# A change to a kernel

A Trainium2 kernel in Tile. Each change is traced through the code before it is run; then its result is given, and at the end why.

## The inputs

From the reference program:

~~~python
kernel_name = 'mk_xattn_seq_d4_seqx_r4_e0be34'
~~~

The reference program's inputs, by name, type and shape:

~~~text
x: float32 [16, 100, 256]
ctx_1024: float32 [16, 361, 256]
L0_xattn_sa_q_W: float32 [256, 256]
L0_xattn_sa_q_b: float32 [256]
L0_xattn_sa_k_W: float32 [256, 256]
L0_xattn_sa_k_b: float32 [256]
L0_xattn_sa_v_W: float32 [256, 256]
L0_xattn_sa_v_b: float32 [256]
L0_xattn_ca_q_W: float32 [256, 256]
L0_xattn_ca_q_b: float32 [256]
L0_xattn_ca_k_W: float32 [256, 256]
L0_xattn_ca_k_b: float32 [256]
L0_xattn_ca_v_W: float32 [256, 256]
L0_xattn_ca_v_b: float32 [256]
L0_xattn_m_Wq: float32 [16, 16, 256]
L0_xattn_m_bq: float32 [16, 16]
L0_xattn_m_Wk: float32 [16, 16, 256]
L0_xattn_m_bk: float32 [16, 16]
L0_xattn_m_Wv: float32 [16, 16, 256]
L0_xattn_m_bv: float32 [16, 16]
L0_xattn_m_Wo: float32 [256, 256]
L0_xattn_m_bo: float32 [256]
L0_xattn_c_Wq: float32 [16, 16, 256]
L0_xattn_c_bq: float32 [16, 16]
L0_xattn_c_Wk: float32 [16, 16, 256]
L0_xattn_c_bk: float32 [16, 16]
L0_xattn_c_Wv: float32 [16, 16, 256]
L0_xattn_c_bv: float32 [16, 16]
L0_xattn_c_Wo: float32 [256, 256]
L0_xattn_c_bo: float32 [256]
L0_xattn_ff_W1: float32 [1024, 256]
L0_xattn_ff_b1: float32 [1024]
L0_xattn_ff_W2: float32 [256, 1024]
L0_xattn_ff_b2: float32 [256]
L0_xattn_ln1_g: float32 [256]
L0_xattn_ln1_b: float32 [256]
L0_xattn_ln2_g: float32 [256]
L0_xattn_ln2_b: float32 [256]
L0_xattn_ln3_g: float32 [256]
L0_xattn_ln3_b: float32 [256]
L1_xattn_sa_wq: float32 [256, 256]
L1_xattn_sa_wk: float32 [256, 256]
L1_xattn_sa_wv: float32 [256, 256]
L1_xattn_sa_wo: float32 [256, 256]
L1_xattn_samlp_wg: float32 [256, 1024]
L1_xattn_samlp_wu: float32 [256, 1024]
L1_xattn_samlp_wd: float32 [1024, 256]
L1_xattn_ca_wq: float32 [256, 256]
L1_xattn_ca_wk: float32 [256, 256]
L1_xattn_ca_wv: float32 [256, 256]
L1_xattn_ca_wo: float32 [256, 256]
L1_xattn_camlp_wg: float32 [256, 1024]
L1_xattn_camlp_wu: float32 [256, 1024]
L1_xattn_camlp_wd: float32 [1024, 256]
L2_xattn_norm1_scale: float32 [256]
L2_xattn_norm2_scale: float32 [256]
L2_xattn_Wq: float32 [256, 256]
L2_xattn_bq: float32 [256]
L2_xattn_Wk: float32 [256, 256]
L2_xattn_bk: float32 [256]
L2_xattn_Wv: float32 [256, 256]
L2_xattn_bv: float32 [256]
L2_xattn_Wz: float32 [256, 256]
L2_xattn_bz: float32 [256]
L2_xattn_Wgz: float32 [256, 256]
L2_xattn_bgz: float32 [256]
L2_xattn_Wgh: float32 [256, 256]
L2_xattn_bgh: float32 [256]
L2_xattn_Wg1: float32 [256, 64]
L2_xattn_bg1: float32 [64]
L2_xattn_Wg2: float32 [64, 256]
L2_xattn_bg2: float32 [256]
L2_xattn_Wgc1: float32 [256, 64]
L2_xattn_bgc1: float32 [64]
L2_xattn_Wgc2: float32 [64, 256]
L2_xattn_bgc2: float32 [256]
L2_xattn_Awq: float32 [256, 256]
L2_xattn_abq: float32 [256]
L2_xattn_Awk: float32 [256, 256]
L2_xattn_abk: float32 [256]
L2_xattn_Awv: float32 [256, 256]
L2_xattn_abv: float32 [256]
L2_xattn_Awo: float32 [256, 256]
L2_xattn_abo: float32 [256]
L2_xattn_Wf1: float32 [256, 1024]
L2_xattn_bf1: float32 [1024]
L2_xattn_Wf2: float32 [1024, 256]
L2_xattn_bf2: float32 [256]
L3_xattn_trans_W: float32 [512, 256]
L3_xattn_trans_b: float32 [256]
~~~

## The kernel

This version passes the check below. Parts that the changes do not touch are left out, as marked.

~~~python
import math
from contextlib import ExitStack, contextmanager
import concourse.bass as bass
import concourse.tile as tile
from concourse import mybir
from concourse.masks import make_identity
from concourse._compat import with_exitstack
F32 = mybir.dt.float32
F32R = mybir.dt.float32r
BF16 = mybir.dt.bfloat16
AF = mybir.ActivationFunctionType
ALU = mybir.AluOpType
AX = mybir.AxisListType
PSUM = bass.MemoryType.PSUM
DRAM = bass.MemoryType.DRAM
P = 128
NB, S, T, D = 16, 100, 361, 256
TC, NTC = 121, 3
TP = TC * NTC
TE = T + 1
TX = 364
FF = 1024
NG, GB = 4, 4
GT = GB * S
# ... lines 25 to 39 left out
def tile_chain(ctx: ExitStack, tc: tile.TileContext, a: dict, out: bass.AP):
    nc = tc.nc
    ctx.enter_context(tc.manual_schedule(engines={mybir.EngineType.PE}))
    const = ctx.enter_context(tc.tile_pool(name="const", bufs=1))
    small = ctx.enter_context(tc.tile_pool(name="small", bufs=4))
# ... lines 45 to 47 left out
    tmp = ctx.enter_context(tc.tile_pool(name="tmp", bufs=3))
    att = ctx.enter_context(tc.tile_pool(name="att", bufs=2))
    with tc.tile_pool(name="warm", bufs=1, space=PSUM) as wps, tc.tile_pool(name="warm_s", bufs=1) as wsb:
# ... lines 51 to 53 left out
        for _ in range(8):
# ... lines 55 to 57 left out
    def vcol(name, c, rows=P):
        k = VCOL[name] + c
        return vec[:rows, k : k + 1]
    def vspan(name, n, rows=P):
# ... lines 62 to 65 left out
    for g in range(NG):
        xs.append(const.tile([P, 2, GT], F32, name=f"x{g}"))
    def load_x(g):
        nc.sync.dma_start(xs[g], xT[:, :, g * GT : (g + 1) * GT])
    ident = const.tile([P, P], F32, name="ident")
# ... lines 71 to 84 left out
    sel4 = tmp.tile([P, 4], F32, tag="t1", name="sel4")
# ... lines 86 to 100 left out
    pexp = [const.tile([S, 4 * S], F32, name=f"P{i}") for i in range(6)]
# ... lines 102 to 108 left out
    def turn(key, of):
        turns[key] = turns.get(key, -1) + 1
        return of[turns[key] % len(of)]
    def wide(v):
        return bass.AP(tensor=v.tensor, offset=v.offset, ap=[list(v.ap[0]), [64, 8], [48, 2], [1, 16]])
    made = [0]
    class Flow:
# ... lines 116 to 119 left out
        def front(self, key, gen):
            self.q.insert(0, (key, gen))
        def step(self, k=0):
# ... lines 123 to 132 left out
        def fill(self, n=1):
            for _ in range(n):
                k = 0
                while k < len(self.q):
                    if not self.free(k):
                        k += 1
                        continue
                    before = made[0]
                    r = self.step(k)
                    if made[0] != before:
                        break
                    if r and r != "end":
                        k += 1
        def need(self, key):
            while key not in self.got:
                k = next(k for k, (o, _) in enumerate(self.q) if o == key)
                if not self.free(k):
                    k = next(i for i, (o, _) in enumerate(self.q) if o[0] != "kv" and o[1] == key[1])
                self.step(k)
            return self.got.pop(key)
# ... lines 153 to 155 left out
    flow = Flow()
# ... lines 157 to 165 left out
    def look_up(out_, in_, func, among=("ln", "gelu", "gelut", "silu"), **kw):
        if table["set"] not in (among if func == AF.Exp else SETS) or func not in SETS[table["set"]][1]:
            table["set"] = next(n for n in among if func in SETS[n][1])
            load = nc.scalar.preload_act_table_set(SETS[table["set"]][0]).ins
            for i in table["used"][-16:]:
                tc.add_manual_dep(load, i.name, NOSYNC, reason="table")
            table["load"], table["used"] = load, []
        with tc.issue_after(table["load"]):
            table["used"].append(nc.scalar.activation(out_, in_, func, **kw).ins)
    NPT = 6
    def clear_pads():
        for t in pexp:
            nc.gpsimd.memset(t[:, T:TP], 0.0)
    REST = "rest"
    def mm(dst, ps):
        made[0] += 1
        n = len(ps)
        for i, (l, r) in enumerate(ps):
            nc.tensor.matmul(dst, lhsT=l, rhs=r, start=i == 0, stop=i == n - 1)
    def mm3(dst, ps, first=True, last=True):
# ... lines 186 to 190 left out
        for i, (l, r) in enumerate(ms):
# ... lines 192 to 194 left out
    def split(hi, lo, src, fast=False):
        nc.vector.tensor_copy(hi, src)
        if fast:
            nc.vector.tensor_tensor(lo, src, hi, ALU.subtract)
        else:
            nc.gpsimd.tensor_tensor(lo, src, hi, ALU.subtract)
    def split_ps(hi, lo, src, bias=None, scale=None):
        if bias is not None:
            nc.scalar.activation(hi, src, AF.Identity, bias=bias)
            nc.vector.scalar_tensor_tensor(lo, src, bias, hi, ALU.add, ALU.subtract)
        else:
# ... lines 206 to 211 stand in the diff
        t = pair()
        for c in range(2):
            split(t[:, 0, c, :], t[:, 1, c, :], x[:, c, :], fast or c == 0)
        return t
    def gcols(t):
        return lambda k: part(t, k, slice(None))
    flip = [0]
    def unit_tile(wp):
        return wp.tile([P, 2, 2, D], F32R, tag="w", name="w")
    def stage_tile(n):
        return stage.tile([P, 2, TX], F32, tag="raw", name="raw")[:, :, :n]
    def load_raw(view):
        raw = stage_tile(D)
        nc.sync.dma_start(raw, view.rearrange("(c p) n -> p c n", p=P))
        return raw
    def unit(wp, view, scale=None, t=None):
        raw = load_raw(view)
        t = unit_tile(wp) if t is None else t
        flip[0] ^= 1
        s = 1.0 if scale is None else scale
        if flip[0]:
            nc.scalar.activation(t[:, 0], raw, AF.Copy, scale=s)
        elif scale is None:
            nc.vector.tensor_copy(t[:, 0], raw)
        else:
            nc.vector.tensor_scalar(t[:, 0], raw, s, None, ALU.mult)
        if scale is None:
            nc.gpsimd.tensor_tensor(t[:, 1], raw, t[:, 0], ALU.subtract)
        else:
            nc.vector.scalar_tensor_tensor(t[:, 1], raw, s, t[:, 0], ALU.mult, ALU.subtract)
# ... lines 242 to 244 left out
    def units_down(wp, name, scale=None):
# ... lines 246 to 248 left out
    def fuse(ps, t, left, right, n=D, at=0, scale=None):
        for ci in range(2):
            b = ps.tile([P, 512], F32, tag="mm", name="fuse_ps")
            mm(b[:, :n], [(left[:, k, ci * P : (ci + 1) * P], right[:, k, :n]) for k in range(2)])
            split_ps(t[:, 0, ci, at : at + n], t[:, 1, ci, at : at + n], b[:, :n], scale=scale)
    def fuse_bias(ps, dst, w, v, add, chunks, rows=P, at=0):
        b = ps.tile([P, 512], F32, tag="mm", name="fuseb_ps")
# ... lines 256 to 258 left out
    def linear(ps, w, x, to, tag="mm"):
# ... lines 260 to 280 left out
        for _ in gen:
# ... lines 282 to 288 left out
        v = ps.tile([P, 512], F32, tag="mm", name="var_ps")
        mm(v[:, :GT], [(ones, sq[:, 0, :])])
        r = tmp.tile([P, GT], F32, tag="t1", name="rstd")
        look_up(r, v[:, :GT], AF.Ln, bias=eps)
        look_up(r, r, AF.Exp, scale=-0.5)
        yield
        return r, sq
    def layernorm(ps, x, gname, bname):
        xa = tmp.tile([P, GT], F32, tag="t1", name="xa")
        nc.vector.tensor_tensor(xa, x[:, 0, :], x[:, 1, :], ALU.add)
        yield REST
        m = ps.tile([P, 512], F32, tag="mm", name="mean_ps")
        mm(m[:, :GT], [(ones, xa)])
        xc = tmp.tile([P, 2, GT], F32, tag="t3", name="xc")
        for c in range(2):
            nc.vector.tensor_tensor(xc[:, c, :], x[:, c, :], m[:, :GT], ALU.subtract)
        yield
        rstd, _ = yield from rstd_of(ps, xc, eps5)
        for c in range(2):
            nc.vector.scalar_tensor_tensor(xc[:, c, :], xc[:, c, :], vcol(gname, c), rstd, ALU.mult, ALU.mult)
            nc.gpsimd.tensor_scalar(x[:, c, :], xc[:, c, :], vcol(bname, c), None, ALU.add)
            yield
    def rmsnorm(ps, x, sname):
        rstd, n = yield from rstd_of(ps, x, eps6)
        t = pair()
        for c in range(2):
            nc.vector.scalar_tensor_tensor(n[:, c, :], x[:, c, :], vcol(sname, c), rstd, ALU.mult, ALU.mult)
            split(t[:, 0, c, :], t[:, 1, c, :], n[:, c, :], fast=c == 0)
        yield
        return t
    def to_dram(src, n, tag):
        dr = dram.tile([2, D, n], F32, tag=tag, name=tag)
        nc.sync.dma_start(
            dr.rearrange("l (c p) t -> p (l c) t", p=P), src[:, :, :, :n].rearrange("p a b t -> p (a b) t").bitcast(F32)
        )
        return dr
# ... lines 325 to 331 stand in the diff
    def project_two(ps, w, x, bias):
        t = twos[0].tile([P, 2, 2, 2, GT], F32R, tag="two", name="two")
        def to(c, b):
            f = tmp.tile([P, GT], F32, tag="t1", name="f2")
            nc.scalar.activation(f, b, AF.Identity, bias=bias(c))
# ... lines 337 to 343 stand in the diff
        e = D // nh
        rs = small.tile([S, nh, 1], F32, tag="rs", name="rs")
        nc.vector.reciprocal(rs[:, :, 0], sums[:, :nh])
        rx = att.tile([S, nh, e], F32, tag="rx", name="rx")
        (nc.vector if nh == 8 else nc.gpsimd).tensor_copy(rx, rs.to_broadcast([S, nh, e]))
        rf = rx.rearrange("p h e -> p (h e)")
        for _ in range(rests):
            yield REST
        tp = ps.tile([P, 512], F32, tag="mm", name="rT_ps")
        made[0] += 1
        for c in range(2):
            nc.tensor.transpose(tp[:, c * S : (c + 1) * S], rf[:, c * P : (c + 1) * P], ident[:S, :S])
# ... lines 356 to 368 stand in the diff
        return [list(range(4 * u, 4 * u + 4)) for u in range(nh // 4)]
    def place(h, nh):
        if nh == 16:
            c, i, j = h // 8, h % 2, (h % 8) // 2
            return c, slice(32 * j, 32 * j + 32), slice(32 * h, 32 * h + 32), i == 0, i == 1
# ... lines 374 to 380 stand in the diff
            return
# ... lines 382 to 411 stand in the diff
                if bl == 0:
                    q[g] = flow.need(("q", g))
                    q[g, "o"] = pair(name="oP")
                    if g + 1 < NG:
                        flow.put(("q", g + 1), pro(g + 1))
                    elif after is not None:
                        after()
                kv[b] = flow.need(("kv", b))
# ... lines 420 to 470 stand in the diff
        for b in range(NB):
            raw = stage_tile(TX)
# ... lines 473 to 479 stand in the diff
        cx = att.tile([P, 2, 2, TX], F32R, tag="cx", name="cx")
        nc.sync.dma_start(
            cx.bitcast(F32), cparts[b].rearrange("l (c p) t -> p l c t", p=P)
        )
        return cx
    def context_kv(ps, b, wk, wv, kbias, nh, free):
        cx = load_context(b)
        yield REST
        t = pair("kc", att, "kc")
# ... lines 489 to 495 stand in the diff
        va = turn("va", vals) if nh == 16 else turn("va4", vals4)
        for c in range(NTC):
            q = ps.tile([P, 512], F32, tag="mm", name="v_ps")
# ... lines 499 to 505 stand in the diff
                yield
        return t, va
    PRODUCTS = ((0, 0), (0, 1), (1, 0))
    def score(e):
        def run(q, bl, k, hs, scs):
            sl = slice(bl * S, (bl + 1) * S)
            by_chunk = {}
            for h, sc in zip(hs, scs):
                by_chunk.setdefault(h * e // P, []).append((h, sc))
            for c, some in by_chunk.items():
                for n, (lq, lk) in enumerate(PRODUCTS):
                    for h, sc in some:
                        at = h * e % P
                        if e == 16:
                            r = slice(at // 32 * 32, at // 32 * 32 + 32)
                            lhs = q[r, lq, c, h % 2, sl]
                        else:
                            r = slice(at, at + e)
                            lhs = q[r, lq, c, sl]
                        nc.tensor.matmul(sc[:S, :TE], lhsT=lhs, rhs=k[r, lk, c, :TE], start=n == 0, stop=n == 2)
        return run
    def self_phase(ps, nh, pro, w, score, epi, mask=None, beside=None, after=None, started=False):
        banks = [[2 * j, 2 * j + 1, 2 * j + 8, 2 * j + 9] for j in range(4)] if nh == 16 else [[0, 2], [1, 3]]
        ng = len(banks) // 2
        m = len(banks[0])
        seq = [(b, u) for b in range(NB) for u in range(ng)]
        N = len(seq)
        q, outs, va, piece, pts = {}, {}, {}, {}, {}
        def soft(n):
            b, u = seq[n]
            g, bl = b // GB, b % GB
            if u == 0:
                if bl == 0:
                    q[g] = flow.need(("q", g))
                    q[g, "o"] = pair(name="oP")
                    if g + 1 < NG:
                        flow.front(("q", g + 1), pro(g + 1))
                    elif after is not None:
                        after()
            scs = [ps.tile([P, 512], F32, tag="sc", name="sc") for _ in range(2)]
            if mask is not None:
                for sc in scs:
                    nc.tensor.matmul(
                        sc[:S, : m * S], lhsT=identr, rhs=mask.rearrange("p a s -> p (a s)"), start=True, stop=False
                    )
            score(q[g], bl, u, scs)
            for j, sc in enumerate(scs):
                hs = banks[2 * u + j]
                s3 = sc[:S, : m * S].rearrange("p (a s) -> p a s", a=m)
                nm = small.tile([S, 4], F32, tag="nm", name="nm", bufs=6)
                nc.vector.tensor_reduce(nm[:, :m], s3, AX.X, ALU.max, negate=True)
                pts[n, j] = pt = turn("P", pexp)
                if turn("whole", (0, 0, 1)):
                    nc.vector.tensor_tensor(
                        pt[:, : m * S].rearrange("p (a s) -> p a s", a=m), s3,
                        nm[:, :m].unsqueeze(2).to_broadcast([S, m, S]), ALU.add,
                    )
                    look_up(pt[:, : m * S], pt[:, : m * S], AF.Exp)
                else:
                    for i in range(m):
                        look_up(
                            pt[:, i * S : (i + 1) * S], sc[:S, i * S : (i + 1) * S], AF.Exp, bias=nm[:, i : i + 1]
                        )
        def turned(n, j):
            b, u = seq[n]
            pt = pts.pop((n, j))
            tp = ps.tile([P, 512], F32, tag="tp", name="pT_ps")
# ... lines 573 to 579 stand in the diff
            g, bl = b // GB, b % GB
            o = ps.tile([P, 512], F32, tag="o", name="o_ps")
            units = head_units(nh)
            half = len(units) // 2 or 1
            for us in (units[:half], units[half:]):
                for hs in us:
                    values(o, hs, nh, va[b], S, lambda k, i: piece[b, hs[i]], 1)
                for hs in us:
                    for h in hs:
                        c, r, cols, new, end = place(h, nh)
                        nc.tensor.matmul(
                            o[r, (2 + c) * S : (3 + c) * S], lhsT=cnt16[h % 2] if nh == 16 else cnt64,
# ... lines 592 to 607 stand in the diff
            else:
# ... lines 609 to 629 stand in the diff
        nj = FF // D
        flow.front(("x", 0), pro(0))
        acc = {}
        def down(g, j, hp):
            if j == 0:
                acc[g] = [ps.tile([P, 512], F32, tag="tp", name="down_ps") for _ in range(2)]
            for c in range(2):
                mm3(
                    acc[g][c][:, :GT], [(wcols(w2[j], kk, c), part(hp, kk, slice(None))) for kk in range(2)],
                    first=j == 0, last=j == nj - 1,
                )
            if j == nj - 1:
                x = xs[g]
                for c, b in enumerate(acc.pop(g)):
                    if b2 is None:
                        nc.vector.tensor_tensor(x[:, c, :], b[:, :GT], x[:, c, :], ALU.add)
                    else:
                        nc.vector.scalar_tensor_tensor(
                            x[:, c, :], b[:, :GT], vcol(b2, c), x[:, c, :], ALU.add, ALU.add
                        )
                if done is not None:
                    done(g)
        before = None
        for g in range(NG):
            X = flow.need(("x", g))
            if g + 1 < NG:
                flow.put(("x", g + 1), pro(g + 1))
            for j in range(nj):
                hp = pair(name="hp")
                for kk in range(2):
                    h = tmp.tile([P, GT], F32, tag="t1", name="hid")
# ... lines 661 to 672 left out
            b = ps.tile([P, 512], F32, tag="sc", name="up_ps")
# ... lines 674 to 680 left out
                b = ps.tile([P, 512], F32, tag="sc", name="up_ps")
# ... lines 682 to 686 left out
    class Ps:
        wide = True
        two = False
        def __init__(self):
            self.p = {
                t: ctx.enter_context(tc.tile_pool(name=f"ps_{t}", bufs=n, space=PSUM))
                for t, n in (("sc", 4), ("sx", 1), ("tp", 1), ("mm", 1), ("o", 1))
            }
        def tile(self, shape, dt, tag, name):
            if tag == "tp" and self.wide:
                tag = turn("tp", ("tp", "sx"))
            if tag == "mm" and self.two:
                tag = turn("mm", ("mm", "o"))
            return self.p[tag].tile(shape, dt, tag=tag, name=name)
    ps = Ps()
    st_lw = ExitStack()
    with ExitStack() as st:
# ... lines 704 to 706 left out
        twos.append(st_first.enter_context(tc.tile_pool(name="twos", bufs=2)))
# ... lines 708 to 710 left out
        def attention0(pre, m, at, w, bs, raws):
            for i, x in enumerate("qkv"):
                raw, nxt = next(raws), next(raws)
# ... lines 714 to 722 left out
            raw = next(raws)
# ... lines 724 to 746 left out
        def pro_s0(g):
            X = split_x(xs[g])
# ... lines 749 to 751 left out
        def score0(q, bl, u, scs):
            _, q, k = q
            sl = slice(bl * S, (bl + 1) * S)
# ... lines 755 to 767 left out
        def pro_c0(g):
            X = split_x(xs[g])
            yield REST
            return (yield from project_two(ps, wc["q"], gcols(X), bc["q"]))
        def epi_c0(g, oP):
            yield REST
            yield from out_residual(ps, wc["o"], oP, xs[g], bc["o"])
            yield from layernorm(ps, xs[g], "ln2_g", "ln2_b")
        def beside():
# ... lines 777 to 781 left out
            for _ in range(8):
# ... lines 783 to 786 left out
        ps.two = True
        for n in (0, 0, 2, 1):
            next(first)
            next(first)
            flow.fill(n)
        flow.fill()
        ps.two = False
        opened = []
        def kv_c0(b, free):
            return context_kv(ps, b, wc["k"], wc["v"], bc["k"], 16, free)
        def first_c0():
            flow.put(("q", 0), pro_c0(0))
# ... lines 799 to 808 stand in the diff
        w2 = units_down(wx, "L0_ff_W2T")
        wu = units_up(wp, "L1_samlp_wu")
        def attention1(pre):
            return [unit(lw, a[f"L1_{pre}_w{x}"], 0.125 if x == "q" else None) for x in "qkvo"]
        def pro_s1(g):
            yield from layernorm(ps, xs[g], "ln3_g", "ln3_b")
            X = split_x(xs[g])
            yield REST
            q = yield from project(ps, wq, gcols(X), pool=(lq, "lq"))
            k = yield from project(ps, wk, gcols(X))
            return X, q, k
        def epi1(w):
            def epi(g, oP):
                yield REST
                yield from out_residual(ps, w, oP, xs[g], None)
            return epi
        wq, wk, wv, wo = attention1("sa")
        ff_phase(
            ps, split_gen, gelu_up(ps, AF.Gelu, w1, "ff_b1"), w2, "ff_b2",
            after=lambda: flow.put(("q", 0), pro_s1(0)),
        )
        def score1(Xqk, bl, u, scs):
            _, q, k = Xqk
            sl = slice(bl * S, (bl + 1) * S)
            for c in range(2):
                for n, (lq, lk) in enumerate(PRODUCTS):
                    for j, sc in enumerate(scs):
                        r = slice(64 * j, 64 * j + 64)
                        nc.tensor.matmul(
# ... lines 838 to 846 stand in the diff
            yield REST
            return (yield from project(ps, wq1, gcols(X), pool=(lq, "lq")))
        def kv_c1(b, free):
            return context_kv(ps, b, wk1, wv1, None, 4, free)
        def first_c1():
            flow.put(("q", 0), pro_c1(0))
            flow.put(("kv", 0), kv_c1(0, lambda: True))
        ff_phase(ps, split_gen, swiglu_up(ps, wg, wu), wd, None, after=first_c1)
# ... lines 855 to 861 stand in the diff
        half2 = sw[:, 9:13]
        made2 = {}
        def prepare2():
            wz, wzz, wqh, wv1 = (unit_tile(lw) for _ in range(4))
            small_w = pair("lq", lq, "small_w").rearrange("p l k t -> p (l k t)")
            wg1 = small_w[:, : 4 * P].rearrange("p (l k n) -> p l k n", l=2, k=2)
            wg2 = small_w[:, 4 * P : 8 * P].rearrange("p (l n) -> p l n", l=2)
            made2.update(wz=wz, wzz=wzz, wqh=wqh, wv1=wv1, wg1=wg1, wg2=wg2)
            for i, (wn, w1n, bn, b1n) in enumerate((("WzT", "Wg1", "bz", "bg1"), ("WkT", "Wgc1", "bk", "bgc1"))):
                raw = load_raw(a[f"L2_{wn}"])
# ... lines 872 to 876 left out
                fuse(ps, wg1, raw, nxt, 64, 64 * i)
                fuse_bias(ps, bg1, nxt, lambda k: vcol(bn, k), vspan(b1n, 1)[64 * i : 64 * i + 64], 1, 64, 64 * i)
                yield
                if i == 0:
                    fuse(ps, wzz, raw, wgz)
                    fuse_bias(ps, bgz, wgz, lambda k: vcol("bz", k), vspan("bgz", 2), 2)
                    nc.vector.tensor_tensor(bgz, bgz, vspan("bgh", 2), ALU.add)
                    yield
            unit(None, a["L2_Wz"], 0.5, wz)
            nc.vector.tensor_scalar(bz, vspan("bz", 2), 0.5, None, ALU.mult)
            g2raw = stage_tile(D)[:, 0, :]
            nc.sync.dma_start(g2raw[:64], a["L2_Wg2"])
            nc.sync.dma_start(g2raw[64:], a["L2_Wgc2"])
            split(wg2[:, 0, :], wg2[:, 1, :], g2raw)
            nc.vector.tensor_scalar(half2[:, 0:2], vspan("bg2", 2), 0.5, None, ALU.mult)
            nc.vector.tensor_scalar(half2[:, 2:4], vspan("bgc2", 2), 0.5, None, ALU.mult)
            yield REST
            raw, nxt = load_raw(a["L2_WqT"]), load_raw(a["L2_Awq"])
# ... lines 895 to 912 left out
    with ExitStack() as st2:
        l2 = st2.enter_context(tc.tile_pool(name="l2", bufs=1, reuse_waits="tile"))
        zt = l2.tile([P, 2, NB, S], F32, name="zt")
        gt = l2.tile([P, 2, NB, S], F32, name="gt")
        ht = l2.tile([P, 2, NB, S], F32, name="ht")
# ... lines 918 to 923 left out
        def prep(g):
            xg = gcols(Xs[g])
            b = ps.tile([P, 512], F32, tag="mm", name="g1_ps")
            mm3(b[:, :GT], [(part(wg1, k, slice(None)), xg(k)) for k in range(2)])
            h = tmp.tile([P, GT], F32, tag="t1", name="gh")
# ... lines 929 to 936 left out
            yield from linear(
                ps, wzz, xg,
                lambda c, b: nc.vector.tensor_scalar(grp(ht, c, g), b, bgz[:, c : c + 1], None, ALU.add), "sc",
            )
            for c in range(2):
                cs = slice(c * P, (c + 1) * P)
                bs = [ps.tile([P, 512], F32, tag="sc", name="g2_ps") for _ in range(2)]
                for n, (lw_, lh) in enumerate(PRODUCTS):
                    for i in range(2):
                        r = slice(64 * i, 64 * i + 64)
                        nc.tensor.matmul(
                            bs[i][:, :GT], lhsT=wg2[r, lw_, cs], rhs=hp[r, lh, :], start=n == 0, stop=n == 2
# ... lines 949 to 951 left out
                for i in range(2):
                    t = tmp.tile([P, GT], F32, tag="t1", name="th")
                    look_up(t, bs[i][:, :GT], AF.Tanh, bias=half2[:, 2 * i + c : 2 * i + c + 1], scale=0.5)
                    ts.append(t)
                nc.vector.tensor_scalar(ts[1], ts[1], 1.0, 0.25, ALU.add, ALU.mult)
                nc.vector.scalar_tensor_tensor(ts[0], ts[0], 1.0, ts[1], ALU.add, ALU.mult)
                nc.vector.tensor_scalar(ts[0], ts[0], 1e-6, 1.0 - 1e-6, ALU.max, ALU.min)
                nc.vector.tensor_scalar(grp(gt, c, g), ts[0], 0.5, None, ALU.add)
                yield
        while any(o[0] == "n" for o, _ in flow.q):
            flow.fill()
        Xs += [flow.need(("n", g)) for g in range(NG)]
        for g in range(NG):
            flow.put(("p", g), prep(g))
        flow.drain()
        for g in range(NG):
# ... lines 968 to 994 stand in the diff
                nc.gpsimd.tensor_tensor(ht[:, :, :, t], th, db, ALU.add)
                yield
        steps = scan()
        def step():
            with tc.high_priority():
                next(steps, None)
        with ExitStack() as st:
            wp = st.enter_context(tc.tile_pool(name="wb", bufs=3, reuse_waits="tile"))
            step()
            awk, awv, awo = (unit(wp, a[f"L2_Aw{x}"]) for x in "kvo")
            def pro_c2(g):
# ... lines 1006 to 1008 left out
                )
            def kv_c2(b, free):
                return context_kv(ps, b, awk, awv, lambda c: vcol("abk", c), 8, free)
            flow.put(("q", 0), pro_c2(0))
            flow.put(("kv", 0), kv_c2(0, lambda: True))
            for n in range(9):
                flow.fill()
                if n % 2:
                    step()
            def epi2(g, oP):
# ... lines 1019 to 1025 stand in the diff
        ps.wide, ps.two = True, True
        wp = st2.enter_context(tc.tile_pool(name="wc", bufs=10, reuse_waits="tile"))
        ctp = st2.enter_context(tc.tile_pool(name="ctp", bufs=2, reuse_waits="tile"))
        w1, w2 = units_up(wp, "L2_Wf1"), units_down(wp, "L2_Wf2")
        for _ in steps:
            pass
        for g in range(NG):
            for c in range(2):
                nc.vector.tensor_tensor(xs[g][:, c, :], xs[g][:, c, :], grp(ht, c, g), ALU.add)
        ff_phase(
            ps, lambda g: rmsnorm(ps, xs[g], "norm2_scale"), gelu_up(ps, AF.Gelu_apprx_tanh, w1, "bf1"), w2, "bf2"
        )
        wt = [unit(wp, a["L3_W"][i * D : (i + 1) * D, :]) for i in range(2)]
        outT = out.rearrange("(c p) t -> p c t", p=P)
        X3, ti3, sc3, pt3, pT3 = {}, {}, {}, {}, {}
        def soft3(b):
            g, bl = b // GB, b % GB
            if b == 0:
                X3[0] = split_x(xs[0])
            if bl == 0:
                ti3[g] = pair(name="ti")
            cx = load_context(b)
            sl = slice(bl * S, (bl + 1) * S)
            sc = ps.tile([P, 512], F32, tag="sc", name="sc")
            mm3(sc[:S, :TE], [(part(X3[g], k, sl), part(cx, k, slice(0, TE))) for k in range(2)])
            nm = small.tile([S, 4], F32, tag="nm", name="nm", bufs=6)
            nc.vector.tensor_reduce(nm[:, 0:1], sc[:S, :T], AX.X, ALU.max, negate=True)
            pt = pt3[b] = turn("P", pexp)
            look_up(pt[:, :T], sc[:S, :T], AF.Exp, ("exp",), bias=nm[:, 0:1], accum_out=nm[:, 1:2])
            nc.vector.reciprocal(nm[:, 2:3], nm[:, 1:2])
            nc.vector.tensor_scalar(pt[:, :T], pt[:, :T], nm[:, 2:3], None, ALU.mult)
        def turned3(b):
            pt = pt3.pop(b)
            tp = ps.tile([P, 512], F32, tag="tp", name="pT_ps")
            for c in range(NTC):
                nc.tensor.transpose(tp[:TC, c * S : (c + 1) * S], pt[:, c * TC : (c + 1) * TC], ident[:S, :S])
            pT = pT3[b] = att.tile([P, 4 * S], F32, tag="pT", name="pT", bufs=NPT)
            evac(pT[:TC, : NTC * S], tp[:TC, : NTC * S], True)
        def weigh3(b):
            g, bl = b // GB, b % GB
            sl = slice(bl * S, (bl + 1) * S)
            ct = ctp.tile([TC, NTC, D], F32, tag="ct", name="ct")
            nc.sync.dma_start(ct, a["ctxp"][b].rearrange("(c p) d -> p c d", p=TC))
            pT = pT3.pop(b)
# ... lines 1070 to 1079 left out
        def last(g):
            X, ti = X3.pop(g), ti3.pop(g)
# ... lines 1082 to 1084 left out
                b = ps.tile([P, 512], F32, tag="mm", name="y_ps")
# ... lines 1086 to 1094 left out
        ps.two = False
# ... lines 1096 to 1164 left out
~~~

## The check

Each version is built for the chip and then run in the instruction-level simulator with its race detector on. The run must end, and the outputs must be finite and agree with the reference within bounds. A version can fail by a data race, a semaphore race, a deadlock, NaN or inf, wrong values, a read of memory that it has not written, or a refusal by the build. The simulator fills memory that was never written with NaN and refuses most reads of bytes that still belong to an earlier tile. Tile gives a tile its slot at its first write; tiles of one tag take their slots in the order in which the code first writes them, while other ready work may be reordered; a deadlock over slots is found when the kernel is built. The race detector takes semaphore waits and drains, with what follows from them, as order. Queue order serves between TensorE's matmuls and transposes, except in the row-tile case below; on another engine it does not order a compute instruction's write after an earlier compute instruction's read, whatever the distance. It also counts as data races, when nothing orders them, two engines on one PSUM bank and 32-partition quadrant, reads included; two matmuls from different row tiles of one tiling mode into one bank and quadrant; and two Pool instructions in which different Q7 cores both read or both write the same 16 partitions, the cores being counted from each operand's start partition. A wait on an engine's compute instruction covers its earlier compute instructions. Most reads of SBUF or PSUM bytes last written under another tensor's name are refused, padding included.

## Change 1, to the kernel above

~~~diff
--- before.py
+++ after.py
@@ -206,6 +206,14 @@
             s = 1.0 if scale is None else scale
             nc.scalar.activation(hi, src, AF.Copy, scale=s)
             nc.vector.scalar_tensor_tensor(lo, src, s, hi, ALU.mult, ALU.subtract)
+    def split_by(hi, lo, src, bias=None, scale=None):
+        f = tmp.tile([P, GT], F32, tag="t1", name="f1")[:, : src.shape[-1]]
+        if bias is not None:
+            nc.scalar.activation(f, src, AF.Identity, bias=bias)
+        else:
+            nc.scalar.activation(f, src, AF.Copy, scale=1.0 if scale is None else scale)
+        nc.gpsimd.tensor_copy(hi, f)
+        nc.gpsimd.tensor_tensor(lo, f, hi, ALU.subtract)
     def pair(tag="xp", pool=None, name="xp"):
         return (pool or pairs).tile([P, 2, 2, GT], F32R, tag=tag, name=name)
     def split_x(x, fast=True):
@@ -325,7 +333,7 @@
     def project(ps, w, x, bias=None, pool=None):
         t = pair(pool[1], pool[0], "lq") if pool else pair("kc", att, "kc")
         yield from linear(
-            ps, w, x, lambda c, b: split_ps(t[:, 0, c, :], t[:, 1, c, :], b, None if bias is None else bias(c))
+            ps, w, x, lambda c, b: split_by(t[:, 0, c, :], t[:, 1, c, :], b, None if bias is None else bias(c))
         )
         return t
     twos = []
@@ -337,7 +345,11 @@
             for i in range(2):
                 m = parity[:, i : i + 1]
                 nc.vector.tensor_scalar(t[:, 0, c, i, :], f, m, None, ALU.mult)
-                nc.vector.scalar_tensor_tensor(t[:, 1, c, i, :], f, m, t[:, 0, c, i, :], ALU.mult, ALU.subtract)
+                if i == 0:
+                    nc.vector.scalar_tensor_tensor(t[:, 1, c, i, :], f, m, t[:, 0, c, i, :], ALU.mult, ALU.subtract)
+                else:
+                    nc.gpsimd.tensor_scalar(f, f, m, None, ALU.mult)
+                    nc.gpsimd.tensor_tensor(t[:, 1, c, i, :], f, t[:, 0, c, i, :], ALU.subtract)
         yield from linear(ps, w, x, to)
         return t
     def recips(ps, sums, nh, rests):
@@ -356,13 +368,10 @@
         rT = att.tile([P, 2 * S], F32, tag="rT", name="rT")
         nc.scalar.copy(rT, tp[:, : 2 * S])
         return rT
-    def normalise(o, rT, oP, bl):
-        of = att.tile([P, 2, S], F32, tag="of", name="of")
-        nc.vector.tensor_tensor(
-            of, o[:, : 2 * S].rearrange("p (c s) -> p c s", c=2), rT.rearrange("p (c s) -> p c s", c=2), ALU.mult
-        )
+    def split_o(of, oP, bl):
         sl = slice(bl * S, (bl + 1) * S)
-        split(oP[:, 0, :, sl], oP[:, 1, :, sl], of)
+        nc.gpsimd.tensor_copy(oP[:, 0, :, sl], of)
+        nc.gpsimd.tensor_tensor(oP[:, 1, :, sl], of, oP[:, 0, :, sl], ALU.subtract)
     def head_units(nh):
         if nh == 16:
             return [[8 * c + i + 2 * j for j in range(4)] for c in range(2) for i in range(2)]
@@ -374,7 +383,7 @@
         e = D // nh
         c, j = h * e // P, (h * e) % P
         return c, slice(j, j + e), slice(h * e, (h + 1) * e), True, True
-    def values(o, hs, nh, va, rows, pT, n):
+    def values(o, hs, nh, va, rows, pT, n, alone=False):
         if nh == 4 and len(hs) == 4:
             for u in range(2):
                 values(o, hs[2 * u : 2 * u + 2], nh, va, rows, lambda k, i: pT(k, 2 * u + i), n)
@@ -382,30 +391,30 @@
         for k in range(n):
             for i, h in enumerate(hs):
                 c, r, cols, new, end = place(h, nh)
+                at = 0 if alone else c * S
                 nc.tensor.matmul(
-                    o[r, c * S : (c + 1) * S], lhsT=va[:rows, k, cols], rhs=pT(k, i),
-                    start=new and k == 0, stop=end and k == n - 1,
+                    o[r, at : at + S], lhsT=va[:rows, k, cols], rhs=pT(k, i),
+                    start=(new or alone) and k == 0, stop=(end or alone) and k == n - 1,
                 )
     def evac(dst, src, act):
         if act:
             nc.scalar.copy(dst, src)
         else:
             nc.vector.tensor_copy(dst, src)
-    def cross_phase(ps, nh, pro, load_kv, score, epi, act_of, after=None, started=False, beat=None, fills=(1, 1), **sets):
+    def cross_phase(ps, nh, pro, load_kv, score, epi, plan, after=None, started=False, beat=None, strict=False, **sets):
         clear_pads()
         units = head_units(nh)
         nu = nh // 4
         seq = [(b, u) for b in range(NB) for u in range(nu)]
         N = len(seq)
-        kv, q, outs, pts, pTs, total = {}, {}, {}, {}, {}, {}
+        kv, q, of, pts, pTs, total, scs, nms = {}, {}, {}, {}, {}, {}, {}, {}
         done = [-1]
-        beat = beat or (lambda: None)
         def kv_of(b):
             flow.front(("kv", b), load_kv(b, lambda: nh != 16 or done[0] >= b - 2))
         if not started:
             flow.put(("q", 0), pro(0))
             kv_of(0)
-        def soft(n):
+        def scores(n):
             b, u = seq[n]
             g, bl = b // GB, b % GB
             if u == 0:
@@ -420,51 +429,87 @@
                 if b + 1 < NB:
                     kv_of(b + 1)
                 total[b] = small.tile([S, 16], F32, tag="sums", name="sums")
-            scs = [ps.tile([P, 512], F32, tag="sc", name="sc") for _ in range(4)]
-            score(q[g], bl, kv[b][0], units[u], scs)
-            for i, (h, sc) in enumerate(zip(units[u], scs)):
-                nm = small.tile([S, 1], F32, tag="nm1", name="nm1", bufs=6)
-                nc.vector.tensor_reduce(nm, sc[:S, :T], AX.X, ALU.max, negate=True)
-                pts[n, i] = pt = turn("P", pexp)
-                look_up(pt[:, :T], sc[:S, :T], AF.Exp, **sets, bias=nm, accum_out=total[b][:, h : h + 1])
-            if u == nu - 1:
-                flow.front(("r", f"b{b}"), recips(ps, total.pop(b), nh, sum(fills)))
-        def turned(n, two):
+            scs[n] = [ps.tile([P, 512], F32, tag="sc", name="sc") for _ in range(4)]
+            score(q[g], bl, kv[b][0], units[u], scs[n])
+        def high(n, i):
+            nms[n, i] = nm = small.tile([S, 1], F32, tag="nm1", name="nm1", bufs=6)
+            nc.vector.tensor_reduce(nm, scs[n][i][:S, :T], AX.X, ALU.max, negate=True)
+        def soft(n, i):
+            b, u = seq[n]
+            h = units[u][i]
+            pts[n, i] = pt = turn("P", pexp)
+            look_up(
+                pt[:, :T], scs[n][i][:S, :T], AF.Exp, **sets, bias=nms.pop((n, i)), accum_out=total[b][:, h : h + 1]
+            )
+            if i == 3:
+                scs.pop(n)
+                if u == nu - 1:
+                    flow.front(("r", f"b{b}"), recips(ps, total.pop(b), nh, plan.count("m")))
+        def turned(n, two, acts):
+            tps = []
             for i in two:
                 pt = pts.pop((n, i))
                 tp = ps.tile([P, 512], F32, tag="tp", name="pT_ps")
                 for c in range(NTC):
                     nc.tensor.transpose(tp[:TC, c * S : (c + 1) * S], pt[:, c * TC : (c + 1) * TC], ident[:S, :S])
+                tps.append(tp)
+            for i, tp, act in zip(two, tps, acts):
                 pTs[n, i] = pT = att.tile([P, 4 * S], F32, tag="pT", name="pT", bufs=NPT)
-                evac(pT[:TC, : NTC * S], tp[:TC, : NTC * S], turn("ev", act_of))
+                evac(pT[:TC, : NTC * S], tp[:TC, : NTC * S], act)
         def weigh(n):
             b, u = seq[n]
+            g, bl = b // GB, b % GB
             if u == 0:
-                outs[b] = ps.tile([P, 512], F32, tag="o", name="o_ps")
-            values(
-                outs[b], units[u], nh, kv[b][1], TC, lambda k, i: pTs[n, i][:TC, k * S : (k + 1) * S], NTC
-            )
+                of[b] = att.tile([P, 2, S], F32, tag="of", name="of")
+            o = ps.tile([P, 512], F32, tag="o", name="o_ps")
+            values(o, units[u], nh, kv[b][1], TC, lambda k, i: pTs[n, i][:TC, k * S : (k + 1) * S], NTC, nh > 4)
+            if nh == 4:
+                nc.vector.tensor_copy(of[b], o[:, : 2 * S].rearrange("p (c s) -> p c s", c=2))
+            elif nh == 16 and u % 2:
+                nc.vector.tensor_tensor(of[b][:, u // 2], o[:, :S], of[b][:, u // 2], ALU.add)
+            else:
+                nc.vector.tensor_copy(of[b][:, u // 2 if nh == 16 else u], o[:, :S])
+            for i in range(4):
+                pTs.pop((n, i))
             if u == nu - 1:
-                g, bl = b // GB, b % GB
-                normalise(outs.pop(b), flow.need(("r", f"b{b}")), q[g, "o"], bl)
+                rT = flow.need(("r", f"b{b}"))
+                f = of.pop(b)
+                nc.gpsimd.tensor_tensor(f, f, rT.rearrange("p (c s) -> p c s", c=2), ALU.mult)
+                split_o(f, q[g, "o"], bl)
                 kv.pop(b)
                 done[0] = b
                 if bl == GB - 1:
                     flow.put(("e", g), epi(g, q[g, "o"]))
-        for n in range(N + 2):
-            if n < N:
-                soft(n)
-            if n >= 2:
-                weigh(n - 2)
-            if 1 <= n <= N:
-                turned(n - 1, (2, 3))
-            beat()
-            flow.fill(fills[0])
-            beat()
-            flow.fill(fills[1])
-            if n < N:
-                turned(n, (0, 1))
-            beat()
+        guard = ExitStack()
+        if strict:
+            guard.enter_context(
+                tc.manual_schedule(engines={mybir.EngineType.DVE, mybir.EngineType.Activation})
+            )
+        with guard:
+            for n in range(N + 2):
+                if n < N:
+                    scores(n)
+                    high(n, 0)
+                    high(n, 1)
+                    soft(n, 0)
+                if n >= 2:
+                    weigh(n - 2)
+                if n < N:
+                    high(n, 2)
+                    soft(n, 1)
+                for k, what in enumerate(plan):
+                    if what == "b" and 1 <= n <= N:
+                        turned(n - 1, (2, 3), (0, nh != 16))
+                    if k == 0 and n < N:
+                        high(n, 3)
+                        soft(n, 2)
+                        soft(n, 3)
+                    if what == "a" and n < N:
+                        turned(n, (0, 1), (0, 1))
+                    if what == "m":
+                        flow.fill()
+                    if what == "s":
+                        beat()
     cparts = []
     def split_context():
         view = a["ctxT"].rearrange("(c p) t -> p c t", p=P)
@@ -473,7 +518,7 @@
             nc.sync.dma_start(raw, view[:, :, b * TX : (b + 1) * TX])
             yield
             cx = att.tile([P, 2, 2, TX], F32R, tag="cx", name="cx")
-            nc.vector.tensor_copy(cx[:, 0], raw)
+            nc.gpsimd.tensor_copy(cx[:, 0], raw)
             nc.gpsimd.tensor_tensor(cx[:, 1], raw, cx[:, 0], ALU.subtract)
             cparts.append(to_dram(cx, TX, f"cx{b}"))
     def load_context(b):
@@ -489,7 +534,7 @@
         for c in range(2):
             q = ps.tile([P, 512], F32, tag="mm", name="k_ps")
             mm3(q[:, :TE], [(wcols(wk, k, c), part(cx, k, slice(0, TE))) for k in range(2)])
-            split_ps(t[:, 0, c, :TE], t[:, 1, c, :TE], q[:, :TE], None if kbias is None else kbias(c))
+            split_by(t[:, 0, c, :TE], t[:, 1, c, :TE], q[:, :TE], None if kbias is None else kbias(c))
             yield
         while not free():
             yield REST
@@ -499,7 +544,7 @@
             sl = slice(c * TC, (c + 1) * TC)
             mm3(q[:TC, :D], [(part(cx, k, sl), part(wv, k, slice(0, D))) for k in range(2)])
             if nh == 16:
-                evac(wide(va[:, c, :]), q[:TC, :D].rearrange("p (a i e) -> p a i e", i=2, e=16), c != 0)
+                evac(wide(va[:, c, :]), q[:TC, :D].rearrange("p (a i e) -> p a i e", i=2, e=16), False)
             else:
                 evac(va[:, c, :D], q[:TC, :D], c != 0)
             if c + 1 < NTC:
@@ -573,7 +618,7 @@
             for i in range(m):
                 nc.tensor.transpose(tp[:S, i * S : (i + 1) * S], pt[:, i * S : (i + 1) * S], ident[:S, :S])
             pT = att.tile([P, 4 * S], F32, tag="pT", name="pT", bufs=NPT)
-            evac(pT[:S, : m * S], tp[:S, : m * S], turn("ev", (0, 1)))
+            evac(pT[:S, : m * S], tp[:S, : m * S], True)
             for i, h in enumerate(banks[2 * u + j]):
                 piece[b, h] = pT[:S, i * S : (i + 1) * S]
         def weigh(b):
@@ -592,16 +637,18 @@
                             rhs=piece.pop((b, h)), start=new, stop=end,
                         )
             va.pop(b)
-            r = att.tile([P, 2 * S], F32, tag="rT", name="rT")
-            nc.vector.reciprocal(r, o[:, 2 * S : 4 * S])
-            normalise(o, r, q[g, "o"], bl)
+            r = att.tile([P, 2, S], F32, tag="rT", name="rT")
+            nc.vector.reciprocal(r, o[:, 2 * S : 4 * S].rearrange("p (c s) -> p c s", c=2))
+            of = att.tile([P, 2, S], F32, tag="of", name="of")
+            nc.vector.tensor_tensor(of, o[:, : 2 * S].rearrange("p (c s) -> p c s", c=2), r, ALU.mult)
+            split_o(of, q[g, "o"], bl)
             if bl == GB - 1:
                 flow.put(("e", g), epi(g, q[g, "o"]))
         def self_v(b):
             X, bl = q[b // GB][0], b % GB
             sl = slice(bl * S, (bl + 1) * S)
             v = va[b] = turn("va", vals)
-            p = ps.tile([P, 512], F32, tag="mm", name="v_ps")
+            p = ps.tile([P, 512], F32, tag="sc", name="v_ps")
             mm3(p[:S, :D], [(part(X, k, sl), part(w["v"], k, slice(0, D))) for k in range(2)])
             if nh == 16:
                 evac(wide(v[:S, 0, :]), p[:S, :D].rearrange("p (a i e) -> p a i e", i=2, e=16), True)
@@ -609,21 +656,21 @@
                 evac(v[:S, 0, :D], p[:S, :D], True)
         if not started:
             flow.put(("q", 0), pro(0))
-        for n in range(N + 2):
+        for n in range(N + 1):
             if n < N:
                 soft(n)
-            if 1 <= n <= N:
-                turned(n - 1, 0)
-            flow.fill()
-            if 1 <= n <= N:
-                turned(n - 1, 1)
-            if n >= 2 and seq[n - 2][1] == ng - 1:
-                weigh(seq[n - 2][0])
+            if n >= 1 and seq[n - 1][1] == ng - 1:
+                weigh(seq[n - 1][0])
             if n < N and seq[n][1] == ng - 1:
                 self_v(seq[n][0])
             if beside is not None and n % 2 == 0:
                 next(beside, None)
             flow.fill()
+            if ng == 1 or n % 2 == 0:
+                flow.fill()
+            if n < N:
+                turned(n, 0)
+                turned(n, 1)
     def hidden_split(hp, kk, h):
         split(hp[:, 0, kk, :], hp[:, 1, kk, :], h, fast=kk == 0)
     def ff_phase(ps, pro, up, w2, b2, after=None, done=None):
@@ -799,10 +846,10 @@
             flow.put(("kv", 0), kv_c0(0, lambda: opened))
         self_phase(ps, 16, pro_s0, w, score0, epi_s0, mask, beside=beside(), after=first_c0, started=True)
         opened.append(True)
+        ps.two = True
         w1 = units_up(wp, "L0_ff_W1T")
-        cross_phase(ps, 16, pro_c0, kv_c0, score(16), epi_c0, (0, 1), started=True)
+        cross_phase(ps, 16, pro_c0, kv_c0, score(16), epi_c0, "bmam", started=True, strict=True)
         st_first.close()
-        ps.two = True
         wx = st.enter_context(tc.tile_pool(name="wx", bufs=4, reuse_waits="tile"))
         lw = st_lw.enter_context(tc.tile_pool(name="lw", bufs=4, side="right", reuse_waits="tile"))
         lq = st_lw.enter_context(tc.tile_pool(name="lq", bufs=2, side="right", reuse_waits="tile"))
@@ -838,9 +885,11 @@
                             sc[:S, c * S : (c + 1) * S], lhsT=q[r, lq, c, sl], rhs=k[r, lk, c, sl],
                             start=n == 0, stop=n == 2,
                         )
+        ps.two = False
         wg = units_up(wp, "L1_samlp_wg")
         wd = units_down(wx, "L1_samlp_wd")
         self_phase(ps, 4, pro_s1, {"v": wv}, score1, epi1(wo), started=True)
+        ps.two = True
         wq1, wk1, wv1, wo1 = attention1("ca")
         def pro_c1(g):
             X = split_x(xs[g])
@@ -855,7 +904,7 @@
         wg1, wu1 = units_up(wp, "L1_camlp_wg"), units_up(wp, "L1_camlp_wu")
         wd1 = units_down(wx, "L1_camlp_wd")
         cross_phase(
-            ps, 4, pro_c1, kv_c1, score(64), epi1(wo1), (0, 1), started=True, fills=(3, 4)
+            ps, 4, pro_c1, kv_c1, score(64), epi1(wo1), "bmmmammmm", started=True
         )
         sw = const.tile([P, 16], F32, name="sw")
         bqh, bg1, bo2, bgz, bz = sw[:, 0:2], sw[:, 2:3], sw[:, 3:5], sw[:, 5:7], sw[:, 7:9]
@@ -968,27 +1017,30 @@
             flow.got.pop(("p", g))
         ps.wide, ps.two = False, False
         wgh = load_raw(a["L2_Wgh"])
+        WIDE = 6
         def scan():
             th = small.tile([P, 2, NB], F32, tag="th", name="th", bufs=2)
             look_up(th, ht[:, :, :, 0], AF.Tanh, ("exp",), scale=0.5)
             nc.vector.scalar_tensor_tensor(ht[:, :, :, 0], th, 1.0, zt[:, :, :, 0], ALU.add, ALU.mult)
             yield
             for t in range(1, S):
+                n = min(t, WIDE)
                 b = ps.tile([P, 512], F32, tag="sx", name="h_ps")
-                u = b[:, : 2 * NB].rearrange("p (c b) -> p c b", c=2)
-                nc.tensor.matmul(u, lhsT=ident, rhs=ht[:, :, :, t], start=True, stop=False)
+                v = b[:, : 2 * NB * n].rearrange("p (c b t) -> p c b t", c=2, t=n)
                 h = ht[:, :, :, t - 1]
                 for c in range(2):
                     for k in range(2):
                         nc.tensor.matmul(
-                            u[:, c], lhsT=wgh[:, k, c * P : (c + 1) * P], rhs=ht[:, k, :, t - 1],
-                            start=False, stop=c == 1 and k == 1,
+                            v[:, c], lhsT=wgh[:, k, c * P : (c + 1) * P], rhs=ht[:, k, :, t - n : t],
+                            start=k == 0, stop=k == 1,
                         )
                 da = small.tile([P, 2, NB], F32, tag="da", name="da", bufs=2)
                 nc.vector.scalar_tensor_tensor(da, h, -0.5, zt[:, :, :, t], ALU.mult, ALU.add)
                 db = small.tile([P, 2, NB], F32, tag="db", name="db", bufs=2)
                 nc.gpsimd.tensor_tensor(db, h, gt[:, :, :, t], ALU.mult)
                 nc.gpsimd.tensor_tensor(db, db, zt[:, :, :, t], ALU.add)
+                u = small.tile([P, 2, NB], F32, tag="u", name="u", bufs=2)
+                nc.vector.tensor_tensor(u, v[:, :, :, n - 1], ht[:, :, :, t], ALU.add)
                 th = small.tile([P, 2, NB], F32, tag="th", name="th", bufs=2)
                 look_up(th, u, AF.Tanh, ("exp",), scale=0.5)
                 nc.gpsimd.tensor_tensor(th, th, da, ALU.mult)
@@ -1019,7 +1071,7 @@
                 yield REST
                 yield from out_residual(ps, awo, oP, xs[g], None)
             cross_phase(
-                ps, 8, pro_c2, kv_c2, score(32), epi2, (1, 0), started=True, beat=step, fills=(2, 2), among=("exp",)
+                ps, 8, pro_c2, kv_c2, score(32), epi2, "bsmmasmms", started=True, beat=step, among=("exp",)
             )
             flow.drain()
         st_lw.close()
~~~

### Trace

1. The hunks in order.
 - `split_by`: new; tmp tag "t1", ACT then two Pool ops.
 - `project`, `context_kv`: use it, into "kc"/"lq".
 - `project_two`: parity 1 goes to Pool, with f scaled in place.
 - `normalise` becomes `split_o` on Pool.
 - `values`: gains `alone`, output at column 0.
 - `cross_phase`: split into scores/high/soft/turned/weigh under a `plan`; one "o" tile per unit, sums in SBUF tag "of"; `strict` fixes DVE and ACT order.
 - `split_context`: copy moves to Pool. `v_ps` evacuation moves to DVE for nh 16.
 - `self_phase`: lag drops from two to one; `v_ps` moves to "sc".
 - `ps.two` toggles and call arguments change.
 - `scan`: WIDE=6 matmul into "sx", the ident matmul is dropped, new small tag "u".

2. `split_by`: does f cover the source? f is [P,400]. `context_kv` passes `q[:, :TE]`, 362 columns, and `project` fills `t[:, 0, c, :]`, 400 columns. ACT reads PSUM, and Pool sees only SBUF, which respects the rule in the Trainium skill's PSUM page that GpSimd cannot touch PSUM. hi is written by Pool and read by Pool, both from partition 0, so each core keeps its own 16 partitions. Closed.

3. t1 has 3 slots and gains a transient user. Could held tiles exhaust them? `layernorm` holds xa over one yield, then r over several; xa's last reader, the mean matmul, is traced before r is created. f lives entirely inside one generator step, and its last reader is traced in that step. One epilogue holds one, and a second reached through REST holds another, leaving one for f. Lines 260 to 280 and 661 to 672 are left out, so further holders cannot be counted. The printed lines show no excess.

4. `project_two`, i==1: DVE reads f for `t[:, 0, c, 1, :]`, and only then does Pool write `f*m`. Tile orders the write after the DVE reads. lo = f*m − hi, the same value as before. m is a [P,1] scalar, a form already used on Pool with `vcol`. Sound.

5. `values` with `alone`. For nh=16, units are [0,2,4,6], [1,3,5,7], [8,10,12,14], [9,11,13,15]. `place` gives r = 32j for j = 0..3, so one unit writes all 128 partitions at columns 0:100. start is True at k=0 on each quadrant. Groups interleave over k but in different quadrants, and the PSUM page says those are independent. u=0 copies to `of[:,0]`, u=1 adds; u=2 copies to `of[:,1]`, u=3 adds. The value matrix for each head fills 32 columns, half of them for the other parity, so the sum restores the former accumulation. For nh=8, c equals u, and each unit copies to `of[:,u]`. For nh=4 the recursion omits `alone`, which is False there, so columns 0:200 fill and one copy takes both. Every byte of "of" is written before Pool multiplies by rT.

6. pexp rotation, six tiles. n=0 uses P0..P3. At n=1, soft 0 and 1 take P4 and P5; then `turned(0,(2,3))` reads P2, P3; then soft 2 and 3 take P0, P1, which `turned(0,(0,1))` read at n=0. n=2 takes P2, P3 after their reads. At n=N only `turned(N-1,(2,3))` remains, and n=N+1 weighs N-1. "b" stands first in every plan, so the order holds throughout. Pads 361:363 are cleared by `clear_pads` after self-attention wrote 400 columns; Tile orders that memset.

7. pT, six slots: at trip n+1, `weigh(n-1)` is traced first, then pieces 2,3 of n, then 0,1 of n+1. Live count is 4+2 = 6, an exact fit. `weigh(n)` then frees four before the next two. No circular wait.

8. `turned` now transposes both tp tiles before either evacuation. With `ps.wide` True, consecutive tiles alternate "tp" and "sx", one bank each, so strict DVE and ACT do not meet a reused bank. In L2 `wide` is False, so both use the one "tp" slot. Does the second transpose wait forever? It waits for the first tile's evacuation, which is traced later but runs on DVE, not on PE. That copy needs only the first transposes and a pT slot freed by an earlier `weigh`. L2 passes no `strict`, so DVE is free to issue it. It costs overlap, not a cycle.

9. Strict order in L0: scores(n) takes all four "sc" banks, whose last readers soft(n-1,0..3) are traced earlier. `nms` is made in high before soft pops it: high 0,1, soft 0, high 2, soft 1, high 3, soft 2, soft 3. Each DVE or ACT instruction depends on earlier-traced work. "o" is now shared with "mm": `weigh` evacuates its tile before returning, and `recips`, kv, layernorm and rstd read theirs inside the same step. `linear` is partly left out. The old code ran L1 self and cross with `two` True.

10. recips: `plan.count("m")` is 2, 7 and 4, matching the old sums (1+1, 3+4, 2+2). It is queued at soft(n,3) and needed at `weigh(n)` two trips later; `need` steps it if unfinished.

11. kv reuse: `done[0] >= b - 2` when scores(4b) needs kv b. weigh(4b-5), which finishes b-2, ran at trip 4b-3. Met.

12. `self_phase`: at trip n, `weigh` handles seq[n-1], whose `turned` and `self_v` ran at trip n-1. For nh=16, four pT pieces per b fit six slots. The last trip n=N weighs b=15. "sc" sees 2 from soft plus 1 from `self_v`, under 4, and each is read before its reuse in trace order. r as [P,2,S] matches o columns 200:400.

13. `scan`: t=1 gives n=1 and rhs column 0; t=3 gives n=3, columns 0..2; t=99 gives n=6, columns 93..98. Output is 2·16·6 = 192 fp32, within one bank. Group c=0 ends before c=1 starts, and `first_mm` clears bits, not data, so c=0 survives. Only column n-1, the product with h(t-1), is used; u adds `ht[:, :, :, t]`, the term ident supplied. DVE reads one PSUM operand. The Pool write to column t comes after that read through th. Older columns are final.

14. L2 beats: 3 per trip over 34 trips is 102, plus the opening ones, against 100 yields; `for _ in steps` takes any remainder. New space is only tag "u", two tiles of 128 bytes data each.

15. No fault follows from the printed lines. The riskiest new access is the second pT transpose into the single "tp" bank in L2, closed by the evacuation on an unpinned DVE. Remaining doubt lies in t1 and "mm"/"o" holding within unprinted lines under strict order. The forecast is a pass.

Verdict before the run: it passes the check (chance of passing: 75 in 100).

### Result

The version passed the check.

## Why change 1 passed

A near version read memory that it had not written, or went out of bounds:

~~~text
RuntimeError: Attempt to read data for sbuf tensor of_3096 (id: 323) accessed memory that's potentially conflicting with
  - of_2751 (line 642, id: 279)
~~~

From that version to this one:

~~~diff
--- before.py
+++ after.py
@@ -469,5 +469,5 @@
                 nc.vector.tensor_tensor(of[b][:, u // 2], o[:, :S], of[b][:, u // 2], ALU.add)
             else:
-                nc.vector.tensor_copy(of[b][:, u * 4 // nh if nh == 16 else u], o[:, :S])
+                nc.vector.tensor_copy(of[b][:, u // 2 if nh == 16 else u], o[:, :S])
             for i in range(4):
                 pTs.pop((n, i))
~~~

The easiest place to break is the per-unit sum in `weigh`. For nh 16 and nh 8, each unit's "o" tile now holds one result at columns 0:100, so `of[b]` must be filled half by half. For nh 16 the units run u = 0, 1, 2, 3, and `u // 2` gives 0, 0, 1, 1. u=0 writes half 0, u=1 adds to it, u=2 writes half 1, and u=3 adds to that through `of[b][:, u // 2]`. Both halves are therefore written before they are read.

The near version wrote `u * 4 // nh`. With nh 16 that is 0 for both u=0 and u=2, so no copy filled half 1. The add at u=3 still indexed half 1 and read it first. The rule, from the check, is that most reads of bytes last written under another tile's name are refused.

The message names an `of` tile read over an older `of` tile. The older one is that of `self_phase`: line 642, counted from the hunk that begins at line 637, is its `of = att.tile(...)`, with the same tag from `att`. The message does not name the reading instruction; by the code it is the add at u=3, the only read of half 1 before anything has written it. Unlike the near version, the simulator accepted this one; no chip run is shown.

The trace in hindsight. The forecast was right. Step 5 decided it: it traced "u=2 copies to `of[:,1]`, u=3 adds", the very line in which the near version differs. One label is false: step 6, "n=0 uses P0..P3". The nh-16 `self_phase` takes 32 × 2 = 64 turns first, and 64 mod 6 is 4, so that cross phase starts at P4; the rotation argument is unaffected. Step 3 (t1 holders) and step 9 (`linear`) rested on left-out lines. Step 5's unused value columns rely on an unprinted initialisation. The pass settles these doubts, and step 8's single "tp" slot, for the build and the simulator only.

To carry over. When a sum moves from one PSUM tile into slices of an SBUF tile, evaluate the copy's index and the add's index for every unit, and check that each slice is copied into before it is added to.
